# A change to a kernel

A Trainium2 kernel in Tile for eight cores. Each change is traced through the code before it is run; then its result is given, and at the end why.

## The inputs

From the reference program:

~~~python
kernel_name = 'mk_sandwich_d1_jaxref_r8_5c4851'
_drawn_inputs = setup_float32
def setup_float32(seed: int=0):
    np.random.seed(seed)
    _w = jnp.asarray
    def _L0_attn_setup():
        import jax, jax.numpy as jnp
        import numpy as np
        B, L, IN_DIM = (4, 256, 128)
        H, D = (16, 64)
        OUT_DIM = 128
        key = jax.random.key(0)
        k1, k2, k3 = jax.random.split(key, 3)
        inputs = jax.random.normal(k1, (B, L, IN_DIM), dtype=jnp.float32)
        W_qkv = jax.random.normal(k2, (IN_DIM, 3 * H * D), dtype=jnp.float32) * IN_DIM ** (-0.5)
        W_out = jax.random.normal(k3, (H * D, OUT_DIM), dtype=jnp.float32) * (H * D) ** (-0.5)
        return {'inputs': inputs, 'W_qkv': W_qkv, 'W_out': W_out}
    _L0_attn_in = _L0_attn_setup()
    def _L0_ffn_setup():
        import jax, jax.numpy as jnp
        import numpy as np
        D_MODEL = 128
        D_FF = 512
        N_EXPERTS = 8
        INIT_SCALE = 0.1
        def _trunc_normal(key, shape, std):
            return std * jax.random.truncated_normal(key, -2.0, 2.0, shape, dtype=jnp.float32)
        key = jax.random.key(0)
        ks = jax.random.split(key, 5)
        x = jax.random.normal(ks[0], (4, 128, D_MODEL), dtype=jnp.float32)
        router_W = _trunc_normal(ks[1], (D_MODEL, N_EXPERTS), INIT_SCALE / np.sqrt(D_MODEL))
        router_b = jnp.zeros((N_EXPERTS,), dtype=jnp.float32)
        W1 = _trunc_normal(ks[2], (N_EXPERTS, D_MODEL, D_FF), INIT_SCALE / np.sqrt(D_MODEL))
        b1 = jnp.zeros((N_EXPERTS, D_FF), dtype=jnp.float32)
        W2 = _trunc_normal(ks[3], (N_EXPERTS, D_FF, D_MODEL), INIT_SCALE / np.sqrt(D_FF))
        b2 = jnp.zeros((N_EXPERTS, D_MODEL), dtype=jnp.float32)
        return {'x': x, 'router_W': router_W, 'router_b': router_b, 'W1': W1, 'b1': b1, 'W2': W2, 'b2': b2}
    _L0_ffn_in = _L0_ffn_setup()
    _d = {'L0_attn_inputs': _L0_attn_in['inputs'], 'L0_attn_W_qkv': _L0_attn_in['W_qkv'], 'L0_attn_W_out': _L0_attn_in['W_out'], 'L0_ffn_router_W': _L0_ffn_in['router_W'], 'L0_ffn_router_b': _L0_ffn_in['router_b'], 'L0_ffn_W1': _L0_ffn_in['W1'], 'L0_ffn_b1': _L0_ffn_in['b1'], 'L0_ffn_W2': _L0_ffn_in['W2'], 'L0_ffn_b2': _L0_ffn_in['b2']}
    _x0 = _d['L0_attn_inputs']
    _d['L0_attn_inputs'] = jax.random.normal(jax.random.fold_in(jax.random.key(0), 1), (2, 1024, 128), dtype=_x0.dtype)
    del _x0
    return _d
def setup_float32(seed=0):
    import zlib
    import numpy as np
    out = dict(_drawn_inputs(seed))
    spreads = {'L0_ffn_router_b': (0.0, 0.1), 'L0_ffn_b1': (0.0, 0.1), 'L0_ffn_b2': (0.0, 0.1)}
    factors = {}
    for name, (base, spread) in spreads.items():
        noise = np.random.default_rng([zlib.crc32(name.encode()), seed]).standard_normal(out[name].shape)
        drawn = base * np.exp(spread * noise) if base else spread * noise
        out[name] = jnp.asarray(drawn.astype(out[name].dtype))
    for name, factor in factors.items():
        out[name] = (out[name] * factor).astype(out[name].dtype)
    return out
def setup_inputs():
    return {k: jnp.asarray(v).astype(jnp.bfloat16) for k, v in setup_float32(0).items()}
~~~

## The kernel

This version passes the check below.

~~~python
from contextlib import ExitStack
from concourse import mybir
import concourse.bass as bass
from concourse.masks import make_identity
F32 = mybir.dt.float32
F16 = mybir.dt.float16
BF = mybir.dt.bfloat16
U32 = mybir.dt.uint32
AF = mybir.ActivationFunctionType
ALU = mybir.AluOpType
GROUPS = [list(range(8))]
BANK = 2048
BOUND = (72 / 16) ** 2
def input_shard_spec():
    return {"L0_attn_inputs": (None, ("core_a", "core_b", "hbm"), None)}
def kernel(tc, ins, outs):
    nc = tc.nc
    x = ins["L0_attn_inputs"]
    wqkv = ins["L0_attn_W_qkv"]
    wout = ins["L0_attn_W_out"]
    rw = ins["L0_ffn_router_W"]
    rb = ins["L0_ffn_router_b"]
    w1 = ins["L0_ffn_W1"]
    b1 = ins["L0_ffn_b1"]
    w2 = ins["L0_ffn_W2"]
    b2 = ins["L0_ffn_b2"]
    out = outs[0]
    with ExitStack() as es:
        cst = es.enter_context(tc.sbuf_pool(name="cst", bufs=1))
        wk = es.enter_context(tc.sbuf_pool(name="wk", bufs=2))
        pP = es.enter_context(tc.sbuf_pool(name="pP", bufs=7))
        ps = es.enter_context(tc.psum_pool(name="ps", bufs=1))
        turn = {"S": 0, "M": 0, "z": 0}
        places = {"S": (0, 2), "M": (6, 7), "z": (0, 1, 2), "O": (4,)}
        def psum(kind, shape, dtype, name):
            n = turn.get(kind, 0)
            turn[kind] = n + 1
            spots = places[kind]
            return ps.tile(shape, dtype, name=f"{name}_{n}", offset=BANK * spots[n % len(spots)])
        xs = cst.tile([128, 2, 128], BF, name="xs")
        nc.sync.dma_start(out=xs[:], in_=x[:, :, :].rearrange("b p d -> p b d"))
        wq = cst.tile([128, 3, 128], BF, name="wq")
        pid = nc.scalar.partition_id()
        nc.scalar.dma_start(
            out=wq[:],
            in_=wqkv[:, :].rearrange("d (t c) -> d t c", t=3)[:, :, bass.ds(pid * 128, 128)],
        )
        nc.scalar.preload_act_table_set("natural_log_exp_and_others")
        eps = cst.tile([128, 1], F32, name="eps")
        nc.vector.memset(eps[:], 1e-5)
        warm = cst.tile([128, 512], F16, name="warm")
        nc.vector.memset(warm[:], 0.0)
        idle = ps.tile([128, 512], F32, name="idle", offset=BANK * 3)
        def keep_warm(n):
            for _ in range(n):
                nc.tensor.matmul(idle[:], lhsT=warm[:, 0:128], rhs=warm[:], start=True, stop=True)
        ident = cst.tile([128, 128], F16, name="ident")
        make_identity(nc, ident[:])
        identf = cst.tile([128, 128], F32, name="identf")
        make_identity(nc, identf[:])
        V = cst.tile([128, 16, 2, 65], F16, name="V")
        nc.gpsimd.memset(V[:, :, :, 64:65], 1.0)
        iota8 = cst.tile([128, 8], F32, name="iota8")
        nc.gpsimd.iota(iota8[:], pattern=[[1, 8]], base=0, channel_multiplier=0, allow_small_or_imprecise_dtypes=True)
        def ln_of(var, tag):
            lnv = wk.tile([128, 1], F32, name="lnv" + tag)
            nc.scalar.activation(lnv[:], var, AF.Ln, bias=eps[:])
            return lnv
        def rstd_of(lnv, tag):
            r = wk.tile([128, 1], F32, name="r" + tag)
            nc.scalar.activation(r[:], lnv[:], AF.Exp, scale=-0.5)
            return r
        def stats(src, tag, pool=None):
            st = wk.tile([128, 6], F32, name="st" + tag)
            mv = (pool or wk).tile([128, 2], F32, name="mv" + tag)
            nc.vector.bn_stats(st[:], src)
            nc.vector.bn_aggr(mv[:], st[:])
            return mv
        XT = [cst.tile([128, 8, 128], F16, name=f"XT{b}") for b in range(2)]
        OT = [cst.tile([128, 8, 128], F16, name=f"OT{b}") for b in range(2)]
        ORx = [cst.tile([128, 8, 128], F16, name=f"OR{b}") for b in range(2)]
        OUTB = [cst.tile([128, 128], BF, name=f"OUTB{b}") for b in range(2)]
        OUTG = [cst.tile([64, 8, 2, 128], BF, name=f"OUTG{b}") for b in range(2)]
        bad = cst.tile([1, 1], F32, name="bad")
        FLG = cst.tile([1, 8, 1], F32, name="FLG")
        mesh = es.enter_context(ExitStack())
        cc = mesh.enter_context(tc.collective(
            replica_groups=GROUPS,
            shared_outs=[t[:] for t in XT + ORx + OUTG + [FLG]], sems=7))
        def send(k, dst, src, **pat):
            cc = link[0]
            inc = cc.remote_dma_broadcast_einops(dst[:], src, remote_sem=cc.sems[k], **pat)
            cc.wait_inc(cc.sems[k], inc, acquire=[dst[:]])
        link = [cc]
        ET = mybir.EngineType
        order = es.enter_context(ExitStack())
        order.enter_context(tc.manual_schedule(engines={ET.PE, ET.Activation, ET.DVE}))
        st6 = [wk.tile([128, 6], F32, name=f"stx{b}") for b in range(2)]
        mvx = [cst.tile([128, 2], F32, name=f"mvx{b}") for b in range(2)]
        for b in range(2):
            nc.vector.bn_stats(st6[b][:], xs[:, b, :])
        for b in range(2):
            nc.vector.bn_aggr(mvx[b][:], st6[b][:])
        lnv = [cst.tile([128, 1], F32, name=f"lnx{b}") for b in range(2)]
        rx = [cst.tile([128, 1], F32, name=f"rx{b}") for b in range(2)]
        for b in range(2):
            nc.scalar.activation(lnv[b][:], mvx[b][:, 1:2], AF.Ln, bias=eps[:])
        for b in range(2):
            nc.scalar.activation(rx[b][:], lnv[b][:], AF.Exp, scale=-0.5)
        keep_warm(9)
        xn = []
        for b in range(2):
            t = cst.tile([128, 128], F16, name=f"xn{b}")
            nc.vector.tensor_scalar(t[:], xs[:, b, :], mvx[b][:, 0:1], rx[b][:], ALU.subtract, ALU.mult)
            xn.append(t)
        gram = ps.tile([128, 2, 64], F32, name="gram", offset=BANK * 4)
        grams = cst.tile([128, 2, 64], BF, name="grams")
        for b in range(2):
            pt = psum("M", [128, 128], F16, "pt")
            nc.tensor.transpose(pt[:], xn[b][:], ident[:])
            t = cst.tile([128, 128], F16, name=f"xnT{b}")
            nc.vector.tensor_copy(t[:], pt[:])
            send(b, XT[b], t[:], repeat="R p c -> S p R c")
            if b == 0:
                for t in range(2):
                    for h in range(2):
                        w = wq[:, t, 64 * h:64 * h + 64]
                        nc.tensor.matmul(gram[64 * h:64 * h + 64, t, :], lhsT=w, rhs=w, start=True, stop=True)
                nc.scalar.copy(grams[:], gram[:])
        prod = ps.tile([128, 64], F32, name="prod", offset=BANK * 5)
        for h in range(2):
            hs = slice(64 * h, 64 * h + 64)
            nc.tensor.matmul(prod[hs, :], lhsT=grams[hs, 0, :], rhs=grams[hs, 1, :], start=True, stop=True)
        keep_warm(3)
        rows = cst.tile([128, 1], F32, name="rows")
        ok = cst.tile([128, 1], F32, name="ok")
        def bound():
            nc.vector.tensor_reduce(rows[:], prod[:], mybir.AxisListType.X, ALU.add, apply_absolute_value=True)
            nc.vector.tensor_scalar(ok[:], rows[:], BOUND, None, ALU.is_le)
        xf32 = []
        xc32 = []
        for b in range(2):
            t = cst.tile([128, 128], F32, name=f"xf32_{b}")
            nc.gpsimd.tensor_copy(t[:], xs[:, b, :])
            xf32.append(t)
            t = cst.tile([128, 128], F32, name=f"xc32_{b}")
            nc.gpsimd.tensor_scalar(t[:], xs[:, b, :], mvx[b][:, 0:1], None, ALU.subtract)
            xc32.append(t)
        wo = cst.tile([128, 8, 128], BF, name="wo")
        w1s = cst.tile([128, 8, 128, 4], BF, name="w1s")
        w2s = cst.tile([128, 8, 4, 128], BF, name="w2s")
        b1r = cst.tile([8, 128, 4], BF, name="b1r")
        b2r = cst.tile([128, 128], BF, name="b2r")
        sel = cst.tile([128, 8, 128], BF, name="sel")
        b1h = cst.tile([128, 4, 8], BF, name="b1h")
        b1t = cst.tile([128, 128], BF, name="b1t")
        nc.gpsimd.memset(b1t[:], 0.0)
        unit = cst.tile([128, 128], BF, name="unit")
        nc.gpsimd.memset(b2r[:], 0.0)
        nc.gpsimd.memset(sel[:], 1.0)
        nc.gpsimd.affine_select(out=sel[:], in_=sel[:], pattern=[[-1, 8], [0, 128]], compare_op=ALU.is_equal, fill=0.0, base=0, channel_multiplier=1)
        b1c = cst.tile([128, 4, 8], F32, name="b1c")
        rwb = cst.tile([128, 8], BF, name="rwb")
        rwf = cst.tile([128, 8], F32, name="rwf")
        rbb = cst.tile([128, 8], BF, name="rbb")
        def load_weights():
            gate = cst.tile([1, 1], F16, name="gate")
            g = nc.sync.dma_start(out=gate[:], in_=XT[1][0:1, 0, 0:1])
            loads = [
                (wo[:], wout[:, :].rearrange("(r p) n -> p r n", p=128)),
                (rwb[:], rw[:, :]),
                (rbb[:], rb[:].unsqueeze(0).to_broadcast([128, 8])),
                (b1r[:], b1[:, :].rearrange("e (p c) -> e p c", c=4)),
                (b2r[0:8, :], b2[:, :]),
            ]
            for e in range(0, 8, 4):
                loads.append((w1s[:, e:e + 4, :, :], w1[e:e + 4, :, :].rearrange("e d (p c) -> d e p c", c=4)))
            for e in range(0, 8, 4):
                loads.append((w2s[:, e:e + 4, :, :], w2[e:e + 4, :, :].rearrange("e (p c) n -> p e c n", c=4)))
            with tc.issue_after(g.ins):
                for dst, src in loads:
                    nc.sync.dma_start(out=dst, in_=src)
        def prep_b1a():
            nc.vector.tensor_copy(rwf[:], rwb[:])
            nc.vector.tensor_copy(unit[:], ident[:])
        def prep_b1b():
            pb = psum("M", [128, 4, 8], BF, "pb")
            for c in range(4):
                nc.tensor.transpose(pb[:, c, :], b1r[:, :, c], unit[0:8, 0:8])
            nc.vector.tensor_copy(b1c[:], pb[:])
            nc.vector.tensor_copy(b1h[:], pb[:])
        def prep_b1c():
            pb = psum("M", [32, 128], BF, "pb2")
            nc.tensor.transpose(pb[:], b1h[:].rearrange("p c e -> p (c e)"), unit[:])
            nc.vector.tensor_copy(b1t[0:32, :], pb[:])
        KT = [[cst.tile([128, 512], F16, name=f"KT{b}{c}") for c in range(2)] for b in range(2)]
        QT = [[cst.tile([128, 512], F16, name=f"QT{b}{c}") for c in range(2)] for b in range(2)]
        def proj(b, c, t):
            xc = XT[b][:, 4 * c:4 * c + 4, :].rearrange("p r c -> p (r c)")
            pm = psum("M", [128, 512], F32, "pm")
            nc.tensor.matmul(pm[:], lhsT=wq[:, t, :], rhs=xc, start=True, stop=True)
            if t:
                nc.vector.tensor_scalar(KT[b][c][:], pm[:], ok[:], None, ALU.mult)
            else:
                nc.vector.tensor_copy(QT[b][c][:], pm[:])
        def proj_first():
            xc = XT[0][:, 0:4, :].rearrange("p r c -> p (r c)")
            parts = []
            for bank, t, lo, hi, eng in ((0, 0, 0, 256, 0), (1, 0, 256, 512, 1), (2, 1, 0, 128, 0), (3, 1, 128, 512, 1)):
                pm = ps.tile([128, 512], F32, name=f"pf{bank}", offset=BANK * bank)
                nc.tensor.matmul(pm[:, 0:hi - lo], lhsT=wq[:, t, :], rhs=xc[:, lo:hi], start=True, stop=True)
                dst = (QT, KT)[t][0][0][:, lo:hi]
                if t and eng:
                    nc.scalar.activation(dst, pm[:, 0:hi - lo], AF.Copy, scale=ok[:])
                elif t:
                    nc.vector.tensor_scalar(dst, pm[:, 0:hi - lo], ok[:], None, ALU.mult)
                elif eng:
                    nc.scalar.copy(dst, pm[:, 0:hi - lo])
                else:
                    nc.vector.tensor_copy(dst, pm[:, 0:hi - lo])
        def projv(b, c):
            pm = psum("M", [128, 4, 128], F32, "pm")
            for t in range(4):
                nc.tensor.matmul(pm[:, t, :], lhsT=XT[b][:, 4 * c + t, :], rhs=wq[:, 2, :], start=True, stop=True)
            blk = 8 * b + 4 * c
            nc.vector.tensor_copy(V[:, blk:blk + 4, :, 0:64], pm[:].rearrange("p t (h e) -> p t h e", h=2))
        steps = []
        for b in range(2):
            for c in range(2):
                js = list(range(4 * c + 4))
                packs = [[(j, 128 * max(0, j - 4 * c))] for j in js[:-2]] + [[(js[-2], 0), (js[-1], 256)]]
                if (b, c) == (1, 1):
                    packs = [packs[i] for i in (0, 4, 5, 6, 1, 2, 3)]
                for i, pk in enumerate(packs):
                    steps.append((b, c, pk, i == 0, i == len(packs) - 1))
        RC = cst.tile([128, 4, 2, 4], F32, name="RC")
        Pt = {}
        otile = {}
        def scores(k):
            b, c, pk, first, last = steps[k]
            s = psum("S", [128, 2, 512], F32, "s")
            for j, col in pk:
                n = 512 - 128 * max(0, j - 4 * c)
                for h in range(2):
                    nc.tensor.matmul(
                        s[:, h, col:col + n],
                        lhsT=KT[b][j // 4][64 * h:64 * h + 64, 128 * (j % 4):128 * (j % 4) + 128],
                        rhs=QT[b][c][64 * h:64 * h + 64, 512 - n:512],
                        start=True, stop=True)
            lo = pk[0][1]
            hi = pk[-1][1] + 512 - 128 * max(0, pk[-1][0] - 4 * c)
            P = pP.tile([128, 2, 512], F16, name="P", tag="P")
            nc.scalar.activation(P[:, :, lo:hi], s[:, :, lo:hi], AF.Exp, scale=0.125)
            for j, col in pk:
                if j >= 4 * c:
                    dg = P[:, :, col:col + 128]
                    nc.gpsimd.affine_select(out=dg, in_=dg, pattern=[[0, 2], [1, 128]], compare_op=ALU.is_ge, fill=0.0, base=0, channel_multiplier=-1)
            Pt[k] = P
        def values(k):
            b, c, pk, first, last = steps[k]
            if first:
                otile[b, c] = psum("O", [128, 2, 512], F32, "o")
            o = otile[b, c]
            P = Pt.pop(k)
            for j, col in pk:
                q0 = max(0, j - 4 * c)
                order = list(range(q0 + 1, 4)) + [q0] if j >= 4 * c else list(range(4))
                for h in range(2):
                    for i, qb in enumerate(order):
                        nc.tensor.matmul(
                            o[:, h, 65 * qb:65 * qb + 65],
                            lhsT=P[:, h, col + 128 * (qb - q0):col + 128 * (qb - q0) + 128],
                            rhs=V[:, 8 * b + j, h, :],
                            start=(j == 0 and i == 0), stop=(last and j == pk[-1][0]), skip_group_check=True)
        onorm = {}
        def normalise(b, c):
            o = otile[b, c]
            oo = o[:, :, 0:260].rearrange("p h (q e) -> p h q e", e=65)
            rc = RC[:, 2 * b + c, :, :]
            nc.vector.reciprocal(rc, oo[:, :, :, 64])
            on = wk.tile([128, 4, 2, 64], F16, name="on")
            for q in range(0, 4, 2):
                nc.vector.tensor_tensor(
                    on[:, q:q + 2, :, :].rearrange("p q h e -> p h q e"), oo[:, :, q:q + 2, 0:64],
                    rc[:, :, q:q + 2].unsqueeze(3).to_broadcast([128, 2, 2, 64]), ALU.mult)
            onorm[b, c] = on
        def flip(b, c):
            on = onorm.pop((b, c))
            pt = psum("M", [128, 4, 128], F16, "ptO")
            for q in range(4):
                nc.tensor.transpose(pt[:, q, :], on[:, q, :, :].rearrange("p h e -> p (h e)"), ident[:])
            nc.vector.tensor_copy(OT[b][:, 4 * c:4 * c + 4, :], pt[:])
        def exchange(b):
            send(2 + b, ORx[b], OT[b][:], rearrange="R p S c -> S p R c")
        F = {}
        def small(name):
            return wk.tile([128, 1], F32, name=name)
        def front1(b):
            a = psum("M", [128, 128], F32, "a")
            for r in range(8):
                nc.tensor.matmul(a[:], lhsT=ORx[b][:, r, :], rhs=wo[:, r, :], start=(r == 0), stop=(r == 7))
            mva = stats(a[:], "a")
            junk = wk.tile([128, 128], F32, name="junk")
            cov = small("cov")
            nc.vector.scalar_tensor_tensor(junk[:], a[:], 1.0 / 64, xc32[b][:], ALU.mult, ALU.mult, accum_out=cov[:])
            F[b] = dict(a=a, mva=mva, cov=cov, acc=None, h={}, y={})
        def front2(b):
            F[b]["la"] = ln_of(F[b]["mva"][:, 1:2], "a")
        def front2b(b):
            F[b]["ra"] = rstd_of(F[b]["la"], "a")
        def front3(b):
            f = F[b]
            tv = small("tv")
            nc.vector.scalar_tensor_tensor(tv[:], f["mva"][:, 1:2], f["ra"][:], f["cov"][:], ALU.mult, ALU.add)
            vu = small("vu")
            nc.vector.scalar_tensor_tensor(vu[:], tv[:], f["ra"][:], mvx[b][:, 1:2], ALU.mult, ALU.add)
            f["vu"] = vu
        def front4(b):
            F[b]["lu"] = ln_of(F[b]["vu"][:], "u")
        def front4b(b):
            F[b]["ru"] = rstd_of(F[b]["lu"], "u")
        def front5(b):
            f = F[b]
            u = wk.tile([128, 128], F32, name="u")
            nc.vector.scalar_tensor_tensor(u[:], f["a"][:], f["ra"][:], xf32[b][:], ALU.mult, ALU.add)
            mr = small("mr")
            nc.vector.tensor_tensor(mr[:], f["mva"][:, 0:1], f["ra"][:], ALU.mult)
            mu = small("mu")
            nc.vector.tensor_tensor(mu[:], mr[:], mvx[b][:, 0:1], ALU.add)
            x2 = wk.tile([128, 128], F32, name="x2")
            nc.gpsimd.tensor_scalar(x2[:], u[:], mr[:], None, ALU.subtract)
            f.update(u=u, mu=mu, x2=x2)
        def front6(b):
            f = F[b]
            xf = wk.tile([128, 128], F32, name="xf")
            nc.vector.tensor_scalar(xf[:], f["u"][:], f["mu"][:], f["ru"][:], ALU.subtract, ALU.mult)
            f["xf"] = xf
        def front7(b):
            f = F[b]
            pt = psum("M", [128, 128], F32, "ptx")
            nc.tensor.transpose(pt[:], f["xf"][:], identf[:])
            xT16 = wk.tile([128, 128], BF, name="xT16")
            nc.vector.tensor_copy(xT16[:], pt[:])
            xT32 = wk.tile([128, 128], F32, name="xT32")
            nc.vector.tensor_copy(xT32[:], pt[:])
            f.update(xT16=xT16, xT32=xT32)
        def router1(b):
            f = F[b]
            pl = psum("M", [128, 8], F32, "pl")
            nc.tensor.matmul(pl[:], lhsT=f["xT32"][:], rhs=rwf[:], start=True, stop=True)
            lg = wk.tile([128, 8], F32, name="lg")
            nc.vector.tensor_tensor(lg[:], pl[:], rbb[:], ALU.add)
            mx = wk.tile([128, 8], F32, name="mx")
            nc.vector.max(out=mx[:], in_=lg[:])
            nmx = small("nmx")
            nc.vector.tensor_scalar(nmx[:], mx[:, 0:1], -1.0, None, ALU.mult)
            ix = wk.tile([128, 8], U32, name="ix")
            nc.vector.max_index(ix[:], mx[:], lg[:])
            f.update(lg=lg, nmx=nmx, ix=ix)
        def router2(b):
            f = F[b]
            ex = wk.tile([128, 8], F32, name="ex")
            sm = small("sm")
            nc.scalar.activation(ex[:], f["lg"][:], AF.Exp, bias=f["nmx"][:], accum_out=sm[:])
            f["sm"] = sm
        def router3(b):
            f = F[b]
            ixf = small("ixf")
            nc.vector.tensor_copy(ixf[:], f["ix"][:, 0:1])
            g = small("g")
            nc.vector.reciprocal(g[:], f["sm"][:])
            gt = wk.tile([128, 8], F32, name="gt")
            nc.vector.tensor_scalar(gt[:], iota8[:], ixf[:], g[:], ALU.is_equal, ALU.mult)
            f["gt"] = gt
        ON_DVE = ((), (3, 5))
        BY_CHUNK = ((1, 3, 5), (2, 4))
        def up_bias(b, e):
            f = F[b]
            z = psum("z", [128, 4, 128], F32, "z")
            if e not in BY_CHUNK[b]:
                rhs = unit[:, 0:32].rearrange("p (c e) -> p c e", e=8)[:, :, e:e + 1].to_broadcast([128, 4, 128])
                nc.tensor.matmul(z[:], lhsT=b1t[:], rhs=rhs, start=True, stop=False, skip_group_check=True)
            f["h"][e] = z
        def up(b, e):
            f = F[b]
            if e not in f["h"]:
                up_bias(b, e)
            z = f["h"][e]
            for c in range(4):
                nc.tensor.matmul(z[:, c, :], lhsT=w1s[:, e, :, c], rhs=f["xT16"][:], start=(e in BY_CHUNK[b] and c == 0), stop=(c == 3), skip_group_check=True)
        def relu(b, e):
            z = F[b]["h"][e]
            hT = wk.tile([128, 4, 128], BF, name="hT", tag="hT", bufs=6)
            if e in ON_DVE[b]:
                nc.vector.tensor_scalar(hT[:], z[:], 0.0, None, ALU.max)
            elif e in BY_CHUNK[b]:
                for c in range(4):
                    nc.scalar.activation(hT[:, c, :], z[:, c, :], AF.Relu, bias=b1c[:, c, e:e + 1])
            else:
                nc.scalar.activation(hT[:], z[:], AF.Relu)
            F[b]["h"][e] = hT
        def down(b, e):
            f = F[b]
            k = e % 3
            if e < 3:
                n = 3 if k < 2 else 2
                f["y"][k] = ps.tile([128, 3, 128], F32, name=f"y{b}{k}", offset=BANK * (3 + k))
                for i in range(n):
                    nc.tensor.matmul(f["y"][k][:, i, :], lhsT=sel[:, e + 3 * i, :], rhs=b2r[:], start=(i == 0), stop=False, skip_group_check=True)
            yv = f["y"][k][:, e // 3, :]
            hT = f["h"].pop(e)
            for c in range(4):
                nc.tensor.matmul(yv, lhsT=hT[:, c, :], rhs=w2s[:, e, c, :], start=False, stop=(c == 3), skip_group_check=True)
        def gather_y(b, e):
            f = F[b]
            gt = f["gt"]
            yv = f["y"][e % 3][:, e // 3, :]
            nacc = wk.tile([128, 128], F32, name="acc", tag=f"acc{b}", bufs=2)
            if f["acc"] is None:
                nc.vector.tensor_scalar(nacc[:], yv, gt[:, e:e + 1], None, ALU.mult)
            else:
                nc.vector.scalar_tensor_tensor(nacc[:], yv, gt[:, e:e + 1], f["acc"][:], ALU.mult, ALU.add)
            f["acc"] = nacc
        def range_check():
            rc = RC[:].rearrange("p g h q -> p (g h q)")
            low = cst.tile([128, 32], F32, name="low")
            nc.gpsimd.tensor_scalar(low[:], rc, 2.0 ** -15, ok[:], ALU.is_ge, ALU.mult)
            high = cst.tile([128, 32], F32, name="high")
            nc.gpsimd.tensor_scalar(high[:], rc, 2.0 ** 9, None, ALU.is_le)
            both = cst.tile([128, 32], F32, name="both")
            nc.gpsimd.tensor_tensor(both[:], low[:], high[:], ALU.mult)
            mine = cst.tile([1, 1], F32, name="mine")
            out_of = cst.tile([128, 32], F32, name="out_of")
            nc.gpsimd.tensor_scalar(out_of[:], both[:], -1.0, 1.0, ALU.mult, ALU.add)
            nc.gpsimd.tensor_reduce(mine[:], out_of[:], mybir.AxisListType.XYZWC, ALU.max)
            send(6, FLG, mine[:], repeat="R p c -> S p R c")
            nc.gpsimd.tensor_reduce(bad[:], FLG[:].rearrange("p r c -> p (r c)"), mybir.AxisListType.XYZWC, ALU.max)
        def back1(b):
            F[b]["mvf"] = stats(F[b]["acc"][:], "f")
        def back2(b):
            f = F[b]
            f["ac"] = wk.tile([128, 128], F32, name="ac")
            nc.vector.tensor_scalar(f["ac"][:], f["acc"][:], f["mvf"][:, 0:1], None, ALU.subtract)
            F[b]["rf"] = rstd_of(ln_of(F[b]["mvf"][:, 1:2], "f"), "f")
        def back3(b):
            f = F[b]
            nc.vector.scalar_tensor_tensor(OUTB[b][:], f["ac"][:], f["rf"][:], f["x2"][:], ALU.mult, ALU.add)
            send(4 + b, OUTG[b], OUTB[b][:], repeat="R (q t) c -> S q R t c", sizes={"t": 2})
            nc.sync.dma_start(out=out[b, :, :].rearrange("(r q t) d -> q r (t d)", q=64, t=2), in_=OUTG[b][:].rearrange("q r t d -> q r (t d)"))
        bound()
        load_weights()
        proj_first()
        extra = {
            0: [lambda: projv(0, 0), lambda: proj(0, 1, 0)],
            2: [lambda: proj(0, 1, 1)],
            4: [lambda: projv(0, 1)],
            5: [lambda: proj(1, 0, 1)],
            6: [lambda: proj(1, 0, 0)],
            7: [lambda: proj(1, 1, 1)],
            9: [prep_b1a],
            10: [lambda: projv(1, 0)],
            11: [lambda: proj(1, 1, 0)],
            12: [prep_b1b],
            14: [lambda: projv(1, 1)],
            15: [lambda: front1(0)],
            16: [lambda: front2(0), prep_b1c],
            17: [lambda: front2b(0), lambda: front3(0)],
            18: [lambda: front4(0), lambda: front4b(0), lambda: front5(0), lambda: front6(0)],
        }
        nsteps = len(steps)
        pend = []
        waiting = []
        def retire(k):
            b, c, _, first, last = steps[k]
            values(k)
            if last:
                normalise(b, c)
                pend.append((k + (4 if c else 6), b, c))
        def flip_due(k):
            if pend and pend[0][0] <= k:
                _, b, c = pend.pop(0)
                flip(b, c)
                if c == 1:
                    exchange(b)
        for k in range(nsteps):
            scores(k)
            for fn in extra.get(k, ()):
                fn()
            waiting.append(k)
            n = 0
            while waiting and waiting[0] <= k - (4 if steps[waiting[0]][3] and waiting[0] else 2) and n < 2:
                retire(waiting.pop(0))
                n += 1
            flip_due(k)
        flip_due(18)
        retire(18)
        front7(0)
        retire(19)
        up(0, 0)
        relu(0, 0)
        router1(0)
        router2(0)
        up(0, 1)
        flip_due(1000)
        relu(0, 1)
        router3(0)
        up(0, 2)
        relu(0, 2)
        down(0, 0)
        up(0, 3)
        relu(0, 3)
        gather_y(0, 0)
        down(0, 1)
        up(0, 4)
        relu(0, 4)
        gather_y(0, 1)
        down(0, 2)
        front1(1)
        front2(1)
        up(0, 5)
        front2b(1)
        relu(0, 5)
        gather_y(0, 2)
        front3(1)
        front4(1)
        down(0, 3)
        up(0, 6)
        front4b(1)
        front5(1)
        relu(0, 6)
        front6(1)
        gather_y(0, 3)
        down(0, 4)
        up(0, 7)
        relu(0, 7)
        front7(1)
        down(0, 5)
        gather_y(0, 4)
        range_check()
        up(1, 0)
        relu(1, 0)
        router1(1)
        down(0, 6)
        up(1, 1)
        router2(1)
        relu(1, 1)
        gather_y(0, 5)
        gather_y(0, 6)
        router3(1)
        down(0, 7)
        up(1, 2)
        relu(1, 2)
        down(1, 0)
        gather_y(0, 7)
        up(1, 3)
        relu(1, 3)
        down(1, 1)
        up(1, 4)
        relu(1, 4)
        gather_y(1, 0)
        back1(0)
        down(1, 2)
        up(1, 5)
        gather_y(1, 1)
        back2(0)
        relu(1, 5)
        down(1, 3)
        up(1, 6)
        relu(1, 6)
        gather_y(1, 2)
        back3(0)
        down(1, 4)
        up(1, 7)
        relu(1, 7)
        gather_y(1, 3)
        down(1, 5)
        gather_y(1, 4)
        down(1, 6)
        gather_y(1, 5)
        down(1, 7)
        gather_y(1, 6)
        gather_y(1, 7)
        back1(1)
        back2(1)
        redo = nc.values_load(bad[:].bitcast(mybir.dt.int32))
        back3(1)
        order.close()
        mesh.close()
        with tc.If(redo != 0):
            K32 = [cst.tile([128, 1024], F32, name=f"K32_{b}") for b in range(2)]
            Q32 = [cst.tile([128, 1024], F32, name=f"Q32_{b}") for b in range(2)]
            def shifted(b):
                for c in range(2):
                    xc = XT[b][:, 4 * c:4 * c + 4, :].rearrange("p r c -> p (r c)")
                    for t, dst in ((0, Q32[b]), (1, K32[b])):
                        pm = psum("M", [128, 512], F32, "pm")
                        nc.tensor.matmul(pm[:], lhsT=wq[:, t, :], rhs=xc, start=True, stop=True)
                        nc.scalar.copy(dst[:, 512 * c:512 * c + 512], pm[:])
                for qb in range(8):
                    n = 128 * qb + 128
                    on = wk.tile([128, 2, 64], F16, name="son")
                    for h in range(2):
                        rows = slice(64 * h, 64 * h + 64)
                        s = psum("S", [128, 2, 512], F32, "ss")
                        for c in range((n + 511) // 512):
                            m = min(512, n - 512 * c)
                            nc.tensor.matmul(s[:, c, 0:m], lhsT=Q32[b][rows, 128 * qb:128 * qb + 128], rhs=K32[b][rows, 512 * c:512 * c + m], start=True, stop=True)
                        sb = wk.tile([128, 1024], F32, name="ssb")
                        nc.scalar.activation(sb[:, 0:n], s[:].rearrange("p c k -> p (c k)")[:, 0:n], AF.Copy, scale=0.125)
                        dg = sb[:, n - 128:n]
                        nc.gpsimd.affine_select(out=dg, in_=dg, pattern=[[-1, 128]], compare_op=ALU.is_ge, fill=-1e30, base=0, channel_multiplier=1)
                        top = small("top")
                        nc.vector.tensor_reduce(top[:], sb[:, 0:n], mybir.AxisListType.X, ALU.max)
                        ntop = small("ntop")
                        nc.gpsimd.tensor_scalar(ntop[:], top[:], -1.0, None, ALU.mult)
                        P = wk.tile([128, 1024], F16, name="sP")
                        total = small("total")
                        nc.scalar.activation(P[:, 0:n], sb[:, 0:n], AF.Exp, bias=ntop[:], accum_out=total[:])
                        rt = small("rt")
                        nc.vector.reciprocal(rt[:], total[:])
                        o = psum("O", [128, 64], F32, "so")
                        for k0 in range(0, qb + 1, 4):
                            kn = min(4, qb + 1 - k0)
                            pt = psum("M", [128, 4, 128], F16, "spt")
                            for kb in range(kn):
                                nc.tensor.transpose(pt[:, kb, :], P[:, 128 * (k0 + kb):128 * (k0 + kb) + 128], ident[:])
                            PT = wk.tile([128, 4, 128], F16, name="sPT")
                            nc.vector.tensor_copy(PT[:, 0:kn, :], pt[:, 0:kn, :])
                            for kb in range(kn):
                                nc.tensor.matmul(o[:], lhsT=PT[:, kb, :], rhs=V[:, 8 * b + k0 + kb, h, 0:64], start=(k0 + kb == 0), stop=(k0 + kb == qb))
                        nc.scalar.activation(on[:, h, :], o[:], AF.Copy, scale=rt[:])
                    pt = psum("M", [128, 128], F16, "spo")
                    nc.tensor.transpose(pt[:], on[:].rearrange("p h e -> p (h e)"), ident[:])
                    nc.scalar.copy(OT[b][:, qb, :], pt[:])
            for b in range(2):
                shifted(b)
            with tc.collective(replica_groups=GROUPS, shared_outs=[t[:] for t in ORx + OUTG], sems=6) as again:
                link[0] = again
                for b in range(2):
                    exchange(b)
                    for step in (front1, front2, front2b, front3, front4, front4b, front5, front6, front7, router1, router2, router3):
                        step(b)
                    for e in range(8):
                        up(b, e)
                        relu(b, e)
                        down(b, e)
                    for e in range(8):
                        gather_y(b, e)
                    back1(b)
                    back2(b)
                    back3(b)
~~~

## The check

Each version is built for the chip and then run in the instruction-level simulator with its race detector on. The run must end, and the outputs must be finite and agree with the reference within bounds. A version can fail by a data race, a semaphore race, a deadlock, NaN or inf, wrong values, a read of memory that it has not written, or a refusal by the build. The simulator fills memory that was never written with NaN and refuses most reads of bytes that still belong to an earlier tile. Tile gives a tile its slot at its first write; tiles of one tag take their slots in the order in which the code first writes them, while other ready work may be reordered; a deadlock over slots is found when the kernel is built.

## Change 1, to the kernel above

~~~diff
--- before.py
+++ after.py
@@ -107,7 +107,7 @@
             nc.scalar.activation(lnv[b][:], mvx[b][:, 1:2], AF.Ln, bias=eps[:])
         for b in range(2):
             nc.scalar.activation(rx[b][:], lnv[b][:], AF.Exp, scale=-0.5)
-        keep_warm(9)
+        keep_warm(8)
         xn = []
         for b in range(2):
             t = cst.tile([128, 128], F16, name=f"xn{b}")
@@ -372,8 +372,8 @@
             gt = wk.tile([128, 8], F32, name="gt")
             nc.vector.tensor_scalar(gt[:], iota8[:], ixf[:], g[:], ALU.is_equal, ALU.mult)
             f["gt"] = gt
-        ON_DVE = ((), (3, 5))
-        BY_CHUNK = ((1, 3, 5), (2, 4))
+        ON_DVE = ((), (3,))
+        BY_CHUNK = ((6, 7), (0, 2, 5))
         def up_bias(b, e):
             f = F[b]
             z = psum("z", [128, 4, 128], F32, "z")
@@ -452,20 +452,20 @@
         proj_first()
         extra = {
             0: [lambda: projv(0, 0), lambda: proj(0, 1, 0)],
-            2: [lambda: proj(0, 1, 1)],
-            4: [lambda: projv(0, 1)],
-            5: [lambda: proj(1, 0, 1)],
-            6: [lambda: proj(1, 0, 0)],
-            7: [lambda: proj(1, 1, 1)],
+            1: [lambda: proj(0, 1, 1)],
+            3: [lambda: proj(1, 0, 1)],
+            4: [lambda: proj(1, 0, 0)],
+            5: [lambda: proj(1, 1, 1)],
+            6: [lambda: proj(1, 1, 0)],
+            7: [lambda: projv(0, 1)],
             9: [prep_b1a],
             10: [lambda: projv(1, 0)],
-            11: [lambda: proj(1, 1, 0)],
             12: [prep_b1b],
-            14: [lambda: projv(1, 1)],
-            15: [lambda: front1(0)],
-            16: [lambda: front2(0), prep_b1c],
-            17: [lambda: front2b(0), lambda: front3(0)],
-            18: [lambda: front4(0), lambda: front4b(0), lambda: front5(0), lambda: front6(0)],
+            14: [prep_b1c, lambda: projv(1, 1)],
+            16: [lambda: front1(0)],
+            17: [lambda: front2(0)],
+            18: [lambda: front2b(0), lambda: front3(0)],
+            19: [lambda: front4(0), lambda: front4b(0), lambda: front5(0), lambda: front6(0)],
         }
         nsteps = len(steps)
         pend = []
@@ -494,48 +494,48 @@
             flip_due(k)
         flip_due(18)
         retire(18)
+        retire(19)
         front7(0)
-        retire(19)
         up(0, 0)
         relu(0, 0)
+        up(0, 1)
+        relu(0, 1)
+        flip_due(1000)
         router1(0)
-        router2(0)
-        up(0, 1)
-        flip_due(1000)
-        relu(0, 1)
-        router3(0)
         up(0, 2)
         relu(0, 2)
+        router2(0)
+        router3(0)
         down(0, 0)
         up(0, 3)
         relu(0, 3)
         gather_y(0, 0)
         down(0, 1)
+        gather_y(0, 1)
+        front1(1)
         up(0, 4)
+        front2(1)
+        front2b(1)
         relu(0, 4)
-        gather_y(0, 1)
         down(0, 2)
-        front1(1)
-        front2(1)
-        up(0, 5)
-        front2b(1)
-        relu(0, 5)
         gather_y(0, 2)
         front3(1)
         front4(1)
-        down(0, 3)
-        up(0, 6)
+        up(0, 5)
         front4b(1)
         front5(1)
+        relu(0, 5)
+        front6(1)
+        down(0, 3)
+        gather_y(0, 3)
+        up(0, 6)
         relu(0, 6)
-        front6(1)
-        gather_y(0, 3)
         down(0, 4)
+        front7(1)
+        gather_y(0, 4)
         up(0, 7)
+        down(0, 5)
         relu(0, 7)
-        front7(1)
-        down(0, 5)
-        gather_y(0, 4)
         range_check()
         up(1, 0)
         relu(1, 0)
~~~

### Trace

1. The hunks in order.
 - `keep_warm(9)` becomes `keep_warm(8)`: one fewer dummy matmul into `idle`, bank 3.
 - `ON_DVE` becomes `((), (3,))` and `BY_CHUNK` becomes `((6, 7), (0, 2, 5))`: these choose who evacuates each `z` tile (banks 0, 1, 2), and whether the bias comes from `b1t` or `b1c`.
 - `extra`: projections, `prep_b1c` and the `front` stages move between score steps. This touches "M" tiles (banks 6, 7), `KT`, `QT`, `V`, `b1t` and `a`.
 - Tail: `retire(19)`, `front7(0)`, the router, `up`/`relu`/`down`/`gather_y` of b=0 and `front1..7(1)` are reordered. This touches banks 0 to 7 and the tags `hT`, `acc0`, `on`.

2. `keep_warm`. Every dummy matmul has `start=True, stop=True` and nothing reads `idle`. The next user of bank 3 is `pf3`, another TensorE write. `warm` is still memset. Closed.

3. Steps list: (0,0) holds steps 0-2, (0,1) 3-9, (1,0) 10-12 and (1,1) 13-19. By the `while` condition, retirement goes k=2:0, 3:1, 4:2, 7:3 and 4, 8:5 and 6, 9:7, 10:8, 11:9, 14:10 and 11, 15:12, 17:13 and 14, 18:15 and 16, 19:17. Steps 18 and 19 are retired in the tail. Flips come at k=8 (0,0), k=13 (0,1) with `exchange(0)`, and k=18 (1,0). Entry (23,1,1) waits for `flip_due(1000)`.

4. Are projections still written before their readers?
 - `QT[0][1]` is written at k=0 and first read by `scores(3)`. `KT[0][1]` is written at k=1 and first read by `scores(7)` (j=4).
 - `KT[1][0]` and `QT[1][0]` (k=3, 4) are read from `scores(10)`. `KT[1][1]` and `QT[1][1]` (k=5, 6) are read from `scores(14)` and `scores(13)`, since the pack order is 0,4,5,6,1,2,3.
 - `projv(0,1)` moves to k=7. It fills `V` blocks 4-7, first used by `values(7)` at k=9. The `values(3)` and `values(4)` at k=7 use blocks 0 and 1.
 - `projv(1,0)` at k=10 serves `values(10)` at k=14. `projv(1,1)` at k=14 serves `values(14)` at k=17.
 All writers precede their readers in code order.

5. Does the earlier `proj(1,0,1)` at k=3 risk a hang? It waits for `XT[1]`. Its send depends only on `pt` for b=1, transposed before `proj_first`, and every core reaches that point without needing step 3. TensorE stalls longer at worst.

6. Now the "M" turn, since `a` stays live from `front1` to `u` in `front5` and there are only two banks. Numbers 0 and 1 are the `pt` tiles. Then: 2 `projv(0,0)` bank 6, 3 `proj(0,1,0)` bank 7, 4 `proj(0,1,1)` 6, 5 `proj(1,0,1)` 7, 6 `proj(1,0,0)` 6, 7 `proj(1,1,1)` 7, 8 `proj(1,1,0)` 6, 9 `projv(0,1)` 7, 10 `flip(0,0)` 6, 11 `projv(1,0)` 7, 12 `pb` 6, 13 `flip(0,1)` 7, 14 `pb2` 6, 15 `projv(1,1)` 7, 16 `a` of b=0 at k=16 in bank 6.
 After `a`: 17 `flip(1,0)` at k=18 takes bank 7, and 18 is `ptx` in `front7(0)`, bank 6. It must wait for `u`, which is issued at k=19, before `front7(0)`. Between them DVE only has `front6` and `normalise(1,1)`, whose inputs TensorE produces earlier. No cycle.

7. Continuing: 19 `flip(1,1)` bank 7, 20 `pl` bank 6, 21 `a` of b=1 bank 7, 22 `ptx` of b=1 bank 6, 23 `pl` of b=1 bank 7. Number 23 needs the `u` of `front5(1)`, issued before `front7(1)`. Number 22 needs `pl` of b=0, read by `lg` in `router1(0)`. An extra "M" tile inside the life of `a` would have closed a loop; none is there.

8. `prep_b1c` at k=14 reads `b1h` (`prep_b1b`, k=12) and `unit` (`prep_b1a`, k=9). Its `b1t` copy precedes the first `up_bias`. `b1c` is complete from k=12, before any chunked relu.

9. Bias paths. For b=0, e=0..5 take the `b1t` matmul with `start=True`, then four with `start=False`; ScalarE applies Relu to the whole tile. For e=6, 7, `up` uses `start=(… and c == 0)`. The Trainium skill's PSUM page says this clears the bank's written bits, so c=1..3 overwrite clear columns. `relu` then adds `b1c[:, c, e:e + 1]`. For b=1, e=0, 2, 5 go the same way; e=3 is on DVE with its bias already in `z`. Is any e in both sets, which would lose a bias? `(3,)` and `(0, 2, 5)` are disjoint. e=5 left `ON_DVE` as it entered `BY_CHUNK`. The bias is added exactly once in all sixteen cases.

10. `z` banks: the fourth call, `up(0,3)`, reuses bank 0 after `relu(0,0)`, already issued. At `up(0,7)`, the eighth call, bank 1 was last held by `up(0,4)`, whose relu is earlier. `up(1,0)` takes bank 2, last held by e=5. Putting `down(0,5)` between `up(0,7)` and `relu(0,7)` consumes only `hT` of e=5. The first `z` follows the last S tile, whose Exp is issued in `scores(19)`.

11. `hT` has six buffers. At most three are outstanding: relu 0, 1, 2, then `down(0,0)`; later 5, 6, 7 less those drained. Every `down(0,e)` follows its relu; `down(0,6)` and `down(0,7)` remain in the unchanged tail.

12. `y`: `down(0,0)` opens bank 3 after the S tiles. Banks 4 and 5 were held by `o` until `normalise(1,1)`, issued in `retire(19)`, before `down(0,1)`. The gathers follow their downs in the order 0, 1, 2, 3, 4, then 5, 6, 7, so `acc0` chains correctly. `router3(0)` sets `gt` before `gather_y(0, 0)`. Same-bank TensorE and DVE accesses are serialised by Tile, and the printed order gives no loop.

13. The b=1 front: `front1(1)` follows `exchange(1)`, issued in `flip_due(1000)`. `front2`, `front2b`, `front3`, `front4`, `front4b`, `front5`, `front6`, `front7` keep their dictionary order, so every key exists. ScalarE reaches `front2(1)` only needing DVE stats, which need TensorE `front1(1)`. TensorE before that needs only `z` banks released by earlier relus and gathers. The b=0 chain at k=16..19 is ordered likewise, with `ORx[0]` sent at k=13.

14. Other pools: `on` has two slots. Its fourth use at `retire(19)` needs `flip(0,1)` from k=13; its third, at k=15, needs k=8. `P` peaks at five of seven. The wk small tiles have one use per b before the `If` block. Collective semaphore indices are unchanged, one per transfer.

15. Weighing: the riskiest new accesses are bank 6 under `a` while the b=0 front is one step later, and the new bias split. The first is closed by `lambda: front5(0)` at k=19 preceding `front7(0)`, the second by the disjoint sets in `ON_DVE` and `BY_CHUNK`. No step found a missing writer, a slot cycle or an altered value beyond rounding, so the forecast is a pass. The remaining doubt lies in the unseen queue placement of the remote sends.

Verdict before the run: it passes the check (chance of passing: 93 in 100).

### Result

The version passed the check.

## Why change 1 passed

A near version deadlocked:

~~~text
concourse.bass_interp.DeadlockException: Deadlock detected!
Tile ptO_17_610 (needed by I-611, InstMatmult from kernel.py::291) is waiting for a slot of tag 'offset=14336 bytes=2048 bufs=1 align_bytes=32' of pool 'ps' (bufs=1); all of that tag's slots are held by a_15_544.
If the tiles on a line above must be live at the same time, raise bufs= for their tag or give some of them another tag.
If tiles on the same bytes must be live at the same time, give one of them other bytes, for example with offset= or a larger ring window.
Core 0, ins I-612, InstMatmult from kernel.py::291 deadlocked waiting for instruction I-611, InstMatmult from kernel.py::291 to start in instruction I-612
[cut]
~~~

From that version to this one:

~~~diff
--- before.py
+++ after.py
@@ -462,6 +462,6 @@
             10: [lambda: projv(1, 0)],
             12: [prep_b1b],
-            14: [lambda: projv(1, 1)],
-            16: [lambda: front1(0), prep_b1c],
+            14: [prep_b1c, lambda: projv(1, 1)],
+            16: [lambda: front1(0)],
             17: [lambda: front2(0)],
             18: [lambda: front2b(0), lambda: front3(0)],
~~~

The weakest place is the two-bank "M" ring around `a`, because `front5(0)`, whose `u` is the last read of `a`, now sits at k=19, after the loop's `flip_due(18)` at k=18.

Counting "M" tiles, `prep_b1c` at k=14 takes number 14 (bank 6), `projv(1, 1)` 15 (bank 7) and `a` 16 (bank 6). The flip of (1,0) is then 17, bank 7, and shares nothing with `a`. Number 18, `ptx`, reuses bank 6, but its transpose is issued after `front5(0)`.

In the near version `projv(1, 1)` was 14, `a` 15 and `pb2` 16. The flip, 17, fell on bank 7, which is offset 14336. The message names that pair: `ptO_17_610` waits for `a_15_544`. The rest follows from the code. The flip's `tensor_copy` on DVE waits for that transpose and stands ahead of `u` in the manual DVE order, so `a` is never released.

The deciding rule comes from code and message: a tile at a fixed offset waits for its predecessor's last use, read or write, which in its engine's manual order must not stand behind work that waits for the new tile.

In the first kernel `a` was also 15 and the flip 17. There `front5(0)` in `extra` entry 18 preceded `flip_due(18)`.

The trace in hindsight. The forecast was right. Step 6 decided it, by numbering the "M" tiles: `a` as 16 in bank 6 and the flip of (1,0) as 17 in bank 7. Step 7 added that an extra tile inside the life of `a` would close a loop; the near version's `pb2` did so. No step the verdict rests on proved false, but some are inexact. Step 13 says that TensorE before `front1(1)` needs only `z` banks released by relus and gathers: the relus alone release `z`, the downs also need banks 3 and 4, the flip and the router need "M" banks 7 and 6, and no gather frees anything there; all these releases are issued earlier, so no loop forms. Step 6 leaves out `mr` and `mu` on DVE, and `front6` takes `ru` from ScalarE, not from TensorE. Step 7's warning holds for the `a` of b=0; one extra tile inside the life of the b=1 `a` would fall on bank 6, and `ptx` on bank 7 would still come after `front5(1)`. Step 15 credits only `front5(0)` preceding `front7(0)`; the flip's own bank, which the near version shows to be decisive, stands in step 6. The doubt about the unseen placement of the remote sends is settled for the simulator only; a chip is not run.

To carry over. When a change moves a stage that takes tiles from a rotating set of fixed PSUM banks, recount every tile's bank, and check that each tile landing on a long-lived tile's bank is issued after that tile's last use.
